# A change to a kernel

A Trainium2 kernel in raw Bass. Each change is traced through the code before it is run; then its result is given, and at the end why.

## The inputs

From the reference program:

~~~python
kernel_name = 'mk_gnn_preln_d4_gnn_r16_ca5f5a'
~~~

The reference program's inputs, by name, type and shape:

~~~text
x: float32 [6250, 128]
src: int32 [206250]
dst: int32 [206250]
edge_attr_10: float32 [206250, 10]
edge_weight: float32 [206250]
L0_gnn_weight: float32 [128, 128]
L0_gnn_bias: float32 [128]
L0_gnn_gamma: float32 [128]
L0_gnn_beta: float32 [128]
L1_gnn_Wq: float32 [128, 128]
L1_gnn_bq: float32 [128]
L1_gnn_Wk: float32 [128, 128]
L1_gnn_bk: float32 [128]
L1_gnn_Wv: float32 [128, 128]
L1_gnn_bv: float32 [128]
L1_gnn_We: float32 [128, 10]
L1_gnn_Wskip: float32 [128, 128]
L1_gnn_bskip: float32 [128]
L1_gnn_gamma: float32 [128]
L1_gnn_beta: float32 [128]
L2_gnn_W: float32 [128, 128]
L2_gnn_b: float32 [128]
L3_gnn_W: float32 [128, 128]
L3_gnn_W_self: float32 [128, 128]
~~~

## The kernel

This version passes the check below. Parts that the changes do not touch are left out, as marked.

~~~python
from contextlib import ExitStack
import concourse.bass as bass
from concourse import mybir
f32, bf16, i32, i16 = mybir.dt.float32, mybir.dt.bfloat16, mybir.dt.int32, mybir.dt.int16
ALU = mybir.AluOpType
ACT = mybir.ActivationFunctionType
AX = mybir.AxisListType
ENG = mybir.EngineType
P = 128
CH = 16
GR = 4
AR = 8
TABLES = 8
# ... lines 14 to 16 left out
def gnn_kernel(nc, x, src, dst, ea, ew, w0, b0, g0, be0, wq, bq, wk, bk, wv, bv, we, wskip, bskip,
               g1, be1, w2, b2, w3, wself, out):
    N, F = x.shape
    E = src.shape[0]
    ED = ea.shape[1]
    assert F == P
    W = (N + P - 1) // P
    NP = W * P
    T = (E + P - 1) // P
    assert T % GR == 0
    GN = T // GR + W - 1
    PB = (GN * GR + P - 1) // P
    PC = PB * P
# ... lines 30 to 33 left out
    FX = F + X1
# ... lines 35 to 38 left out
    assert FAR >= NP + P
    FULL = N // P
    REST = N - FULL * P
    BLK = [(b, min(4, W - b)) for b in range(0, W, 4)]
    NB = len(BLK)
    QB = [(b, min(3, W - b)) for b in range(0, W, 3)]
    NQ = len(QB)
    assert N % 2 == 0
    FW = N // 2
    FP = T + FW - 1
    NBK = (FP + 63) // 64
    FB = NBK // 2
    assert FB * P == FP and FP == NBK * 64
    FA = (FW + P - 1) // P
    J = 2 * W
    HB = 16
    NPL = NBK // 4
# ... lines 56 to 61 stand in the diff
    W1 = W + 1
    ROWS = P * W1
    def by_partition(t):
        return t.rearrange("(p w) f -> p w f", p=P)
    src_t, dst_all = dram("src_tiles", [PC, P], i32), dram("dst_tiles", [PC + 1, P], i32)
    dst_t = dst_all[0:PC, :]
    ew_t, ea_t = dram("weight_tiles", [PC, P], f32), dram("attr_tiles", [PC, P * ED], f32)
    ea_p = dram("attr_pairs", [PC, P * ED], f32)
    ea_x = dram("attr_parts", [GQ, XP, GR, P], bf16)
    q_d = dram("window_queries", [P, W, P], f32)
    x_d = dram("window_query_extras", [3, X1, NP], bf16)
    loc_p = dram("local_dst_pairs", [PC, P], bf16)
    win_d = dram("window_of_pair", [PC, 1], i16)
    table = dram("gather_table", [ROWS, F], f32)
# ... lines 76 to 82 stand in the diff
    ctx = ExitStack()
    with ctx:
        def sb(name, shape, dt=f32):
            return ctx.enter_context(nc.sbuf_tensor(name, shape, dt))
        def sem(name):
            return ctx.enter_context(nc.semaphore(name))
        X = sb("X", [P, W, F])
        NH = max(W * F, CH * FX + CH * P + GR * P + AR * FX)
        NR1 = max((3 * W * FX + 1) // 2, 5 * CH * P, 4 * PC, FB * 2 * P, (3 * W * P + 1) // 2, 2 * TABLES * 4 * P)
        hflat = sb("H", [P, NH])[:, :]
        H = hflat[:, 0:W * F].rearrange("p (w f) -> p w f", f=F)
        HT = sb("HT", [P, max(NP, 2 * P * ED + PC, 2 * PC, 3 * CH * P)])[:, :]
        accflat = sb("ACC", [P, max(W * FX, 2 * PC + FW + 1, 4 * PC, 3 * FP // 2)])[:, :]
        ACC = accflat[:, 0:W * FX].rearrange("p (w f) -> p w f", f=FX)
        r1 = sb("R1", [P, NR1])[:, :]
        R2 = sb("R2", [P, 2 * CH * P], f32)
        G = sb("G", [P, CH, FX])
        cols_pc = sb("cols_pc", [P, max(PC + 2 * GQ, (FP + J * HB) // 2)])[:, :]
# ... lines 101 to 103 left out
        l2 = sb("l2", [P, J * HB // 2 + 2 * P])[:, :]
# ... lines 105 to 111 left out
        ident = sb("ident", [P, P])
# ... lines 113 to 137 left out
        at = 2 * P * ED
# ... lines 139 to 159 left out
        at = P + 5
# ... lines 161 to 171 left out
        at = 0
# ... lines 173 to 179 left out
        at = (at + FA * FB + 1) // 2
# ... lines 181 to 217 left out
        at = 0
        GT = r1[:, at:at + 2 * GR * P].rearrange("p (u j e) -> p u j e", u=2, j=GR)
        at += 2 * GR * P
        GX = r1[0:XX, at:at + AR * GR * P // 2].bitcast(bf16).rearrange("p (u m) -> p u m", u=AR)
        at += AR * GR * P // 2
        masked = r1[:, at:at + 3 * GR * P].rearrange("p (k m) -> p k m", k=3)
        BEHIND = at + 3 * GR * P
        assert BEHIND <= NR1
        penalty = r2b[:, 2 * CH * P:4 * CH * P].rearrange("p (u j e) -> p u j e", u=2, j=CH)
        G_att = [G[:, :, :], hflat[:, 0:CH * FX].rearrange("p (j f) -> p j f", f=FX)]
        at = CH * FX
        locrow = hflat[:, at:at + CH * P].bitcast(bf16).rearrange("p (u m) -> p u m", u=2)
        at += CH * P
        ET = hflat[:, at:at + GR * P].rearrange("p (j n) -> p j n", n=P)
        at += GR * P
        sums = hflat[:, at:at + AR * FX].rearrange("p (j f) -> p j f", f=FX)
        assert at + AR * FX <= NH
# ... lines 235 to 237 left out
        EXT = r1[0:X1, 0:NP]
        FG = (FB + 3) // 4
        ew_rows = l2[:, 0:2 * 4 * P].rearrange("p (u j e) -> p u j e", u=2, j=4)
        w_parts = cols_pc[:, PC:PC + 3 * 2 * P].bitcast(bf16).rearrange("p (k m) -> p k m", k=3)
        at = FP + (NBK * W + 1) // 2
        w_rem = accflat[:, at:at + 4 * P]
# ... lines 244 to 252 stand in the diff
        hot_s2 = G[:, :, :].rearrange("p j f -> p (j f)")[:, 0:P * HB].bitcast(bf16).rearrange("p (u g j q) -> p u g j q", u=2, g=HB // 2, j=P)
        ramp2 = G[:, :, :].rearrange("p j f -> p (j f)")[:, P * HB:P * HB + P].bitcast(bf16).rearrange("p (j q) -> p j q", q=2)
        pieces = [r2b[:, k * J * HB:(k + 1) * J * HB] for k in range(5)] + [cols_pc.bitcast(bf16)[:, FP:FP + J * HB]]
# ... lines 256 to 262 stand in the diff
        for _ in range(7):
            pieces_a.append(accflat[:, at:at + J * HB // 2].bitcast(bf16).rearrange("p (g j q) -> p g j q", g=HB // 2, j=J))
            at += J * HB // 2
        hot_wa, hot_va = [pieces_a[0:3], pieces_a[3:6]], pieces_a[6]
        ramp_a = accflat[:, at:at + P].bitcast(bf16).rearrange("p (j q) -> p j q", q=2)
# ... lines 268 to 279 stand in the diff
        psum = ctx.enter_context(nc.psum_tensor("psum", [P, 8, 512], f32))
        def bank4(b):
            return psum[:, b, :].rearrange("p (k f) -> p k f", f=P)
        def dep(s):
            return psum[:, s // 3, (s % 3) * FX:(s % 3 + 1) * FX]
# ... lines 285 to 287 left out
        s_x = sem("x_loaded")
# ... lines 289 to 314 left out
        s_al = [sem(f"weighted_block_then_adjacency_loaded{k}") for k in range(3)]
# ... lines 316 to 352 left out
        s_use = sem("rows_used")
        s_z = sem("sums_ready")
        s_tr = sem("block_transposed")
        s_trc = sem("block_copied")
# ... lines 357 to 386 left out
        s_acc = sem("attention_added")
# ... lines 388 to 390 left out
        s_wo = sem("weighted_one_hots_written")
        s_wb = sem("weighted_adjacency_built")
# ... lines 393 to 399 stand in the diff
        s_ta = sem("sources_added")
        s_out = sem("output_stored")
        block = ctx.enter_context(nc.Block())
        TAIL = T * P - E
        assert 0 < TAIL and 0 < REST
        def fills(t, fill, m, end):
            for r0, r1_, c0 in [(T - 1, T, (P - TAIL) * m)] + [(r, min(r + P, end), 0) for r in range(T, end, P)]:
# ... lines 407 to 414 left out
        def load_windows(eng, first, n):
            return nc.values_load_multi_w_load_instructions(
                win[0:1, bass.ds(first, n)], engines=[eng], min_val=0, max_val=W - 1,
# ... lines 418 to 422 left out
        assert PC % CH == 0 and GN >= 2 * AR
        def slot(p):
            return G_att[p // CH % 2][:, p % CH, :]
        def load_places(first, n):
            return nc.values_load_multi_w_load_instructions(
                put[0:1, bass.ds(first, n)], engines=[ENG.SP], min_val=0, max_val=W + AR - 1,
                skip_runtime_bounds_check_because="a window's number, or one of the places after them")[1]
# ... lines 430 to 435 stand in the diff
                return []
            return [PRE_N + 16 * m + u for u in range(16) if 3 * NB * u // 16 + 1 == place_]
        def one_hots_before(n):
            return [(PRE_CH + 4 * m + j, k) for m in range(NPL) for j in range(4) for k in range(5)
                    if 4 * NB * m + 3 * NB * 4 * j // 16 + 1 - 10 + 2 * k == n]
        @block.sync
        def _(sp):
# ... lines 443 to 450 left out
            sp.dma_start(X[:, 0:FULL, :], x[0:FULL * P, :].rearrange("(w p) f -> p w f", p=P)).then_inc(s_x, 16)
            sp.dma_start(X[0:REST, FULL, :], x[FULL * P:N, :]).then_inc(s_x, 16)
# ... lines 453 to 508 left out
            sp.dma_start(keep_d, X[:, :, :]).then_inc(s_x, 16)
# ... lines 510 to 516 left out
            def load_attrs(m):
# ... lines 518 to 520 left out
                sp.dma_start(G_att[m // 2 % 2][:, h:h + CH // 2, F + 1:FX],
# ... lines 522 to 529 left out
                parts = ea_x[k].rearrange("r j e -> r (j e)").unsqueeze(0).broadcast_to([3, XP, GR * P])
                sp.dma_start(GX[:, k % AR, :], parts).then_inc(s_qw[k % AR], 16)
            def put_sums(k):
# ... lines 533 to 538 stand in the diff
                sp.wait_ge(s_qx, 2 * b + 2)
                sp.dma_start(x_d[:, :, w0_ * P:(w0_ + n) * P].rearrange("i a m -> a i m"), QX3[:, :, w0_ * P:(w0_ + n) * P]).then_inc(s_qd, 16)
            sp.wait_ge(s_att, 1)
# ... lines 542 to 546 left out
            def load_columns(i):
                o = columns_a if i < NPRE else columns2
                if i not in (0, 1, NPRE, NPRE + 1):
# ... lines 550 to 571 stand in the diff
                    if g % GR == 0:
                        places = load_places(g, GR)
                    put_sums(g)
                    if g % 4 == 0 and (g // 4 + 2) * GR < GN:
                        load_rows(g // 4 + 2)
                    if g % 2 == 1 and 2 * (g // 2 + 4) < GN:
                        load_attrs(g // 2 + 4)
# ... lines 579 to 596 stand in the diff
            sp.wait_ge(s_mo, 3 * NB)
            load_block(1)
            sp.wait_ge(s_h, 3)
            sp.dma_start(by_partition(table)[:, 0:W, :], H).then_inc(s_tab, 16)
            for i in range(2, NPRE):
                load_block(i)
                if i % 3 == 1 and 2 <= i // 3 + 1 < NPL:
                    load_columns(NPRE + i // 3 + 1)
# ... lines 605 to 607 left out
            for b in range(NBK):
                if b >= 3:
                    sp.wait_ge(s_ag, NBK + b - 2)
                sp.dma_start(adj3[b % 3].rearrange("p w c -> p (w c)"), adj_d[b]).then_inc(s_al[b % 3], 16)
# ... lines 612 to 614 left out
            sp.dma_start(out[0:FULL * P, :].rearrange("(w p) f -> p w f", p=P), X[:, 0:FULL, :]).then_inc(s_out, 16)
            sp.dma_start(out[FULL * P:N, :], X[0:REST, FULL, :]).then_inc(s_out, 16)
            sp.wait_ge(s_out, 32)
        @block.gpsimd
        def _(pool):
# ... lines 620 to 679 left out
            def add_nodes(l):
                for b in range(NBK):
                    first = pool.value_load(node0[0:1, b:b + 1], min_val=0, max_val=2 * FW - 2)
# ... lines 683 to 685 left out
                    pool.dma_start(agg_d[l][bass.ds(first, P), :], node_s[:, b % 2, :], accum_op=ALU.add).then_inc(s_pd, 16)
# ... lines 687 to 695 left out
            for p in range(GN * GR):
# ... lines 697 to 699 left out
                pool.indirect_dma_start(out=slot(p)[:, 0:F], out_offset=None, in_=table, in_offset=edge).then_inc(s_g[p // GR % 8], 16)
            pool.wait_ge(s_acc, GN)
            pool.wait_ge(s_tab, 48)
            for b in range(NBK):
                if b >= 2:
                    pool.wait_ge(s_tm, NB * (b - 1))
                nodes = bass.IndirectOffsetOnAxis(ap=nidx[:, b:b + 1], axis=0)
                pool.indirect_dma_start(out=h_node[:, b % 2, :], out_offset=None, in_=table, in_offset=nodes).then_inc(s_hx[b % 2], 16)
            add_nodes(1)
        @block.vector
        def _(v):
# ... lines 711 to 871 left out
            v.wait_ge(s_x, 32)
# ... lines 873 to 929 left out
            def pair_one_hots(q):
# ... lines 931 to 936 left out
                tt(hot_v[:, u], val_c[:, at].rearrange(twos, q=2).unsqueeze(2).broadcast_to([P, HB // 2, J, 2]),
                   ramp[:, 0:J, :].unsqueeze(1).broadcast_to([P, HB // 2, J, 2]), ALU.is_equal).then_inc(s_o1, 1)
# ... lines 939 to 982 left out
            for w0_, n in BLK:
                o = ACC[:, w0_:w0_ + n, 0:F]
                tt(o, o, dinv_b[:, w0_:w0_ + n, :], ALU.mult).then_inc(s_z, 1)
            v.wait_ge(s_z, NB)
            def batch_norm(l, use, gamma, beta):
# ... lines 988 to 990 left out
                step(ts(mean, total, -1.0 / N, None, ALU.mult))
                v.sem_inc(s_bnc, 1)
                v.wait_ge(s_bnq, l + 1)
                step(ts(dev, sq, 1.0 / N, BN_EPS, ALU.mult, ALU.add))
                v.sem_inc(s_bnv, 1)
                v.wait_ge(s_bns, l + 1)
                step(v.reciprocal(inv, dev))
                step(tt(inv, inv, gamma, ALU.mult))
# ... lines 999 to 1005 stand in the diff
                    if full:
                        o = X[:, w0_:w0_ + full, :]
                        ins = tt(o, o, bank4(4 + b % 2)[:, 0:full, :], ALU.add)
                    if full < n:
                        o = X[0:REST, FULL, :]
                        ins = tt(o, o, bank4(4 + b % 2)[0:REST, full, :], ALU.add)
# ... lines 1012 to 1025 left out
            step(ts(anew, same_w, -2.0 * NOTHING, NOTHING, ALU.mult, ALU.add))
            step(ts(stay, same_w, 2.0 * NOTHING, -NOTHING, ALU.mult, ALU.add))
# ... lines 1028 to 1046 left out
            v.wait_ge(s_trc, 2 * NB)
# ... lines 1048 to 1052 left out
            def mask_rows(c):
                v.wait_ge(s_lr[c % 2], 16 * (c // 2 + 1))
                ts(penalty[:, c % 2], pairs(locrow[:, c % 2, :]), row[:, 0:1], MASKED, ALU.not_equal, ALU.mult).then_inc(s_mem, 1)
            def hot_step(q, k):
# ... lines 1057 to 1072 left out
                elif k == 1:
                    if q >= 1:
                        v.wait_ge(s_wo, q)
                    tt(hv, columns[:, 0].rearrange(twos, q=2).unsqueeze(2).broadcast_to([P, HB // 2, J, 2]),
                       rp[:, 0:J, :].unsqueeze(1).broadcast_to([P, HB // 2, J, 2]), ALU.is_equal).then_inc(s_hv, 1)
                else:
                    if k == 2:
                        v.wait_ge(s_hv, q + 1)
                    ins = tt(hw[k - 2], hv, columns[:, k].rearrange(twos, q=2).unsqueeze(2).broadcast_to([P, HB // 2, J, 2]), ALU.mult)
# ... lines 1082 to 1086 left out
            for k in range(GN + 5):
                p, q = k - 1, k - 4
                if p in range(GN):
# ... lines 1090 to 1092 left out
                if q in range(GN):
                    v.wait_ge(s_use, q + 1)
                    v.wait_ge(s_c, q + 1)
                    if q:
                        v.wait_ge(s_acc, q)
# ... lines 1098 to 1104 stand in the diff
                        v.wait_ge(s_et, p - 2)
                    if p * GR % CH == 0:
# ... lines 1107 to 1113 left out
                    if k % 4 == 2 and (k // 4 + 1) * CH < GN * GR:
# ... lines 1115 to 1118 left out
                if k < 2 * PRE_CH:
                    for j in range(2) if k % 2 == 0 else range(2, 5):
                        hot_step(k // 2, j)
            v.wait_ge(s_acc, GN)
            den = lns[:, 0, :]
            for b, (w0_, n) in enumerate(BLK):
                c = next(c for c in range(4) if b < NB * (c + 1) // 4)
                if b == NB * c // 4:
                    at = slice(w0_, min(W, 4 * (NB * (c + 1) // 4)))
                    v.wait_ge(s_ea[c], 16 * len(range(c, (GN + 1) // 2, 4)) + 16)
# ... lines 1129 to 1131 left out
                tt(o, o, den[:, w0_:w0_ + n].unsqueeze(2).broadcast_to([P, n, FX]), ALU.mult).then_inc(s_agn, 1)
# ... lines 1133 to 1137 left out
            def add_sources(n):
                w0_, k = BLK[n % NB]
                o = HT[:, w0_ * P:(w0_ + k) * P]
                v.wait_ge(s_tm, n + 1)
# ... lines 1142 to 1151 left out
            def add_blocks(use):
                for b, (w0_, n) in enumerate(BLK):
                    v.wait_ge(s_mo, use * NB + b + 1)
                    o = X[:, w0_:w0_ + n, :]
                    tt(o, o, bank4(2 + b % 2)[:, 0:n, :], ALU.add).then_inc(s_moc, 1)
# ... lines 1157 to 1171 left out
        def _(t):
            def mm(o, lhs_t, rhs, start=True, stop=True):
                return nc.tensor.matmul(o, lhs_t, rhs, start=start, stop=stop)
# ... lines 1175 to 1178 left out
            nc.tensor.transpose(psum[0:X1, 5, 0:P], VX[:, :], ident[:, :]).then_inc(s_wt, 1)
            t.wait_ge(s_cmp, 1)
            mm(psum[:, 7, 0:1], ones[:, :], order).then_inc(s_cmps, 1)
            t.wait_ge(s_cmp, 2)
            t.wait_ge(s_wtc, 1)
            for b in range((W1F + 511) // 512):
# ... lines 1185 to 1187 left out
                last_ins = mm(o, ones[:, :], before_window[:, at], start=False)
            last_ins.then_inc(s_cmps, 1)
            t.wait_ge(s_cmp, 3)
            mm(psum[:, 7, 0:K1], fourth[:, :], cnt_k).then_inc(s_cmps, 1)
            t.wait_ge(s_fd, 1)
            for b in range(PB):
                last_ins = mm(psum[:, 6, 0:FA], tile_b[:, b, :], tile_a[:, b, :], start=b == 0, stop=b == PB - 1)
            last_ins.then_inc(s_hs, 1)
            t.wait_ge(s_fd, 2)
            mm(psum[:, 6, P:P + FA], until, hist, stop=False)
            mm(psum[:, 6, P:P + FA], ones[:, :], hist_x, start=False).then_inc(s_hs, 1)
            t.wait_ge(s_fd, 3)
            for a in range(FA):
                last_ins = mm(psum[:, 6, 2 * P:2 * P + FB], bnd_r[:, a, :], bnd_c[:, a, :], start=a == 0, stop=a == FA - 1)
            last_ins.then_inc(s_hs, 1)
            t.wait_ge(s_fd, 4)
            mm(psum[:, 6, 3 * P:3 * P + FB], until, step_at, stop=False)
            mm(psum[:, 6, 3 * P:3 * P + FB], ones[:, :], step_x, start=False).then_inc(s_hs, 1)
            t.wait_ge(s_fd, 6)
            for k in range(4):
                last_ins = mm(psum[:, 7, k * FB:(k + 1) * FB], spread[:, k, :], wof_f)
            last_ins.then_inc(s_hs, 1)
            PG = (PB + 3) // 4
            t.wait_ge(s_loc, 1)
            def to_columns(a, rows):
                for g in range(PG):
                    n = min(4, PB - 4 * g)
                    for j in range(n):
                        last_ins = nc.tensor.transpose(bank4(g)[:, j, :], rows[:, 4 * g + j, :], ident[:, :])
                    last_ins.then_inc(s_pt, 1)
# ... lines 1218 to 1222 left out
            for g in range((FB + 3) // 4):
# ... lines 1224 to 1226 left out
                for k, rows in enumerate((fine_dst, fine_src)):
                    for j in range(min(4, FB - 4 * g)):
                        last_ins = nc.tensor.transpose(bank4(2 * k + g % 2)[:, j, :], rows[:, 4 * g + j, :], ident[:, :])
                    last_ins.then_inc(s_ft, 1)
            t.wait_ge(s_fval, 2)
            for b in range(NBK):
                last_ins = mm(psum[:, 4, b:b + 1], in_pair[:, 64 * b:64 * b + 64, :].rearrange("p q d -> p (q d)"), ones_b[:, :])
            last_ins.then_inc(s_hs, 1)
            t.wait_ge(s_fval, 3)
            for b in range(NBK):
                last_ins = mm(psum[:, 5, 0:W], node_l[:, b, :], node_w[:, b, :], start=b == 0, stop=b == NBK - 1)
            last_ins.then_inc(s_deg, 1)
            t.wait_ge(s_dg, 1)
            def build(b, u):
# ... lines 1241 to 1245 left out
                for k in range(8):
                    q = 8 * (u % 2) + k
                    last_ins = mm(psum[:, 2 * (u % 2) + k // 4, k % 4 * P:k % 4 * P + J],
                                  hot_s[:, n // 2 % 2, q // 2, :, q % 2], hot_v[:, n // 2 % 2, q // 2, :, q % 2])
                last_ins.then_inc(s_bm, 1)
            def aggregate(l, b, block, windows):
                for w in windows:
                    last_ins = mm(psum[:, 4 + b % 2, 0:3 * F], block[:, w, :], H3[:, w, :, :].rearrange("p k f -> p (k f)"),
                                  start=w == 0, stop=w == W - 1)
                if w == W - 1:
                    last_ins.then_inc(s_ag, 1)
            def merge(l, b):
# ... lines 1258 to 1263 left out
                mm(psum[:, 6 + b % 2 * l, 0:F], merge_s[:, b % 2, :], sum_s[:, b % 2, :]).then_inc(s_mg, 1)
            def transposes(use, view, given=None, rows=P):
                t.wait_ge(s_trc, use * NB)
                for b, (w0_, n) in enumerate(BLK):
                    if given is not None:
                        t.wait_ge(given, b + 1)
                    if b >= 2:
                        t.wait_ge(s_trc, use * NB + b - 1)
                    for j in range(n):
                        last_ins = nc.tensor.transpose(bank4(b % 2)[0:rows, j, :], view(w0_ + j), ident[:, :])
                    last_ins.then_inc(s_tr, 1)
# ... lines 1275 to 1280 left out
            def transposes_back(l):
                t.wait_ge(s_bn, l + 1)
                for b, (w0_, n) in enumerate(BLK):
                    if b >= 2:
                        t.wait_ge(s_btc, l * NB + b - 1)
                    for j in range(n):
                        w = w0_ + j
                        m = min(P, N - w * P)
                        last_ins = nc.tensor.transpose(bank4(4 + b % 2)[0:m, j, :], HT[:, w * P:w * P + m], ident[:, :])
                    last_ins.then_inc(s_bt, 1)
            def turn_weights(g):
# ... lines 1292 to 1295 left out
                for j in range(n):
                    last_ins = nc.tensor.transpose(bank4(7)[:, j, :], ew_rows[:, g % 2, j, :], ident[:, :])
                last_ins.then_inc(s_ft, 1)
# ... lines 1299 to 1315 left out
            t.wait_ge(s_trc, NB)
# ... lines 1317 to 1321 left out
            t.wait_ge(s_trc, 2 * NB)
            products(1, lambda bank, w, n: mm(psum[:, bank, 0:n * P], WT[:, 0, :], HT[:, w * P:(w + n) * P]))
            t.wait_ge(s_moc, 2 * NB)
            for b, (w0_, n) in enumerate(BLK):
# ... lines 1326 to 1328 left out
                mm(psum[:, 4 + b % 2, 0:n * P], C[:, 0:F], QT[:, w0_ * P:(w0_ + n) * P])
                mm(psum[0:X1, 6 + b % 2, 0:n * P], C[:, F:FX], QT[:, w0_ * P:(w0_ + n) * P]).then_inc(s_q, 1)
# ... lines 1331 to 1333 left out
            def build_weighted(n):
                beside = n < PRE_N
# ... lines 1336 to 1340 left out
                if n >= 2:
                    t.wait_ge(s_we, n - 1 if beside else max(PRE_N, n - 2))
                for k in range(4):
                    r = 4 * i + k
                    for part in range(3):
# ... lines 1346 to 1360 stand in the diff
                    if k >= 4:
                        t.wait_ge(s_etc, k - 3)
                    for j in range(GR):
                        last_ins = nc.tensor.transpose(bank4(5)[:, j, :], masked[:, (k - 3) % 3, j * P:(j + 1) * P], ident[:, :])
# ... lines 1365 to 1370 stand in the diff
                        t.wait_ge(s_min, k - 2)
                    t.wait_ge(s_qw[(k - 1) % AR], 48 * ((k - 1) // AR + 1))
                    o = psum[:, 3 + (k - 1) % 2, :]
                    mm(o, extras[(k - 1) % AR], GX[:, (k - 1) % AR, :], stop=False)
                    last_ins = mm(o, queries[:, (k - 1) % AR, :], GT[:, (k - 1) % 2, :, :].rearrange("p j e -> p (j e)"), start=False)
                    last_ins.then_inc(s_row, 1)
                if k in range(GN):
# ... lines 1378 to 1380 left out
                    for j in range(GR):
                        last_ins = nc.tensor.transpose(bank4(0)[:, j, :], slot(GR * k + j)[:, 0:F], ident[:, :])
# ... lines 1383 to 1388 stand in the diff
            def attention_out(bank, w, n):
                nodes = slice(w * P, (w + n) * P)
                o = psum[:, bank, 0:n * P]
# ... lines 1392 to 1430 stand in the diff
                    o = bank4(bank)[:, j, :]
                    mm(o, HT[:, (w + j) * P:(w + j + 1) * P], WT[:, 3, :], stop=False)
                    ins = mm(o, ones[0:1, :], b2row[:, :], start=False)
# ... lines 1434 to 1436 left out
            for b in range(NBK + 1):
                if b < NBK:
                    t.wait_ge(s_al[b % 3], 16 * (len(range(b % 3, NPRE, 2)) * (b % 3 < 2) + b // 3 + 1))
# ... lines 1440 to 1449 left out
            t.wait_ge(s_trc, 6 * NB)
            def plain_out(bank, w, n):
                for j in range(n):
                    o = bank4(bank)[:, j, :]
# ... lines 1454 to 1458 left out
        def _(act):
            def activation(o, a, f, **kw):
                return nc.scalar.activation(o, a, f, **kw)
# ... lines 1462 to 1468 left out
            act.dma_start(C[:, F + 1:FX], we).then_inc(s_w, 16)
# ... lines 1470 to 1475 left out
            activation(WT[:, :, :], bank4(6), ACT.Copy).then_inc(s_wtc, 1)
            def layer_norm(l):
                act.wait_ge(s_lnc, l + 1)
                activation(HT[:, 0:NP], hflat[:, 0:NP], ACT.Square).then_inc(s_lnq, 1)
# ... lines 1480 to 1482 left out
            for g in range((FB + 3) // 4):
                n = min(4, FB - 4 * g)
                act.wait_ge(s_ft, 2 * g + 2)
                activation(sl_c[:, 4 * g * P:(4 * g + n) * P], psum[:, 2 + g % 2, 0:n * P], ACT.Copy).then_inc(s_fts, 1)
            act.wait_ge(s_dg, 1)
            activation(dinv[:, :], dinv[:, :], ACT.Sqrt).then_inc(s_dgr, 1)
            def copy_nodes(l, b):
# ... lines 1490 to 1493 left out
                activation(node_s[:, b % 2, :], psum[:, 6 + b % 2 * l, 0:F], ACT.Copy).then_inc(s_me, 1)
            def attr_high(k):
# ... lines 1496 to 1498 left out
                activation(ea_parts[:, 0, 1:X1, :], rows_ea[:, k % 2, :].rearrange("p (e a) -> p a e", a=ED), ACT.Copy).then_inc(s_ahm, 1)
            def attr_middle(k):
                act.wait_ge(s_arl, 2 * k + 1)
                activation(ea_parts[:, 1, 1:X1, :], ea_rem, ACT.Copy).then_inc(s_ahm, 1)
            def weights_high(g):
# ... lines 1504 to 1507 left out
                activation(w_parts[:, 0, 0:n], psum[:, 7, 0:n], ACT.Copy).then_inc(s_fts, 1)
            act.wait_ge(s_h, 1)
            activation(H3[:, :, 0, :], H, ACT.Copy).then_inc(s_hhi, 1)
            for b in range(NBK + 2):
                for u in range(8):
# ... lines 1513 to 1518 left out
                    if b < NBK:
# ... lines 1520 to 1524 left out
                        activation(adj[:, b % 2, :, 16 * u:16 * u + 16].rearrange("p w (q d) -> p w q d", d=2),
                                   units.rearrange("p q (d w) -> p w q d", d=2), ACT.Copy).then_inc(s_ev, 1)
                    if u == 5 and b >= 2:
                        copy_nodes(0, b - 2)
            def copy_blocks(use, o, rows=P):
                for b, (w0_, n) in enumerate(BLK):
                    act.wait_ge(s_tr, use * NB + b + 1)
                    activation(o[:, w0_ * P:(w0_ + n) * P], psum[0:rows, b % 2, 0:n * P], ACT.Copy).then_inc(s_trc, 1)
            def sum_products(use, o, func, bias):
                for b, (w0_, n) in enumerate(BLK):
                    end = min((w0_ + n) * P, N)
# ... lines 1536 to 1542 left out
            def batch_norm(l, func, scratch):
                act.wait_ge(s_bnc, l + 1)
                activation(scratch[:, 0:N], HT[:, 0:N], ACT.Square, bias=bns[:, 1:2], accum_out=bns[:, 2:3]).then_inc(s_bnq, 1)
# ... lines 1546 to 1548 left out
                activation(HT[:, 0:N], HT[:, 0:N], func, bias=bns[:, 5:6], scale=bns[:, 4:5]).then_inc(s_bn, 1)
            copy_blocks(0, HT)
            sum_products(0, HT, ACT.Identity, cols[:, 0:1])
# ... lines 1552 to 1556 left out
            copy_blocks(1, HT)
            use_products(1, QT, ACT.Identity, cols[:, 7:8], -SCALE)
            for b, (w0_, n) in enumerate(BLK):
                act.wait_ge(s_q, b + 1)
                activation(QX3[:, 0, w0_ * P:(w0_ + n) * P], psum[0:X1, 6 + b % 2, 0:n * P], ACT.Copy).then_inc(s_qh, 1)
                activation(QT[:, w0_ * P:(w0_ + n) * P], psum[:, 4 + b % 2, 0:n * P], ACT.Copy).then_inc(s_qh, 1)
            act.wait_ge(s_att, 1)
            act.wait_ge(s_qd, 32 * NB)
            oldm, newm, dif, corr = (att[:, k, :] for k in range(4))
            def copy_weighted(n):
# ... lines 1567 to 1585 stand in the diff
                        act.wait_ge(s_use, k - 3)
                    activation(ET, bank4(5), ACT.Copy).then_inc(s_etc, 1)
                if k - 2 in range(GN):
# ... lines 1589 to 1591 left out
                    activation(e, e, ACT.Exp, bias=newm[:, p % CH:p % CH + 1], scale=-1.0).then_inc(s_exp, 1)
                    act.wait_ge(s_dif, p + 1)
                    activation(corr[:, p % CH:p % CH + 1], dif[:, p % CH:p % CH + 1], ACT.Exp).then_inc(s_c, 1)
# ... lines 1595 to 1605 stand in the diff
            batch_norm(1, ACT.Identity, AGT)
            layer_norm(2)
            act.wait_ge(s_h, 3)
# ... lines 1609 to 1620 stand in the diff
            act.wait_ge(s_h, 4)
            activation(H3[:, :, 0, :], H, ACT.Copy).then_inc(s_hhi, 1)
            for b in range(NBK):
                copy_nodes(1, b)
            copy_blocks(4, HT)
# ... lines 1626 to 1630 left out
def kernel(**inputs):
# ... lines 1632 to 1637 left out
    for name in _INS:
        a = _np.ascontiguousarray(inputs[name])
        arrays[f"in_{name}_dram"] = a
        args.append(nc.dram_tensor(f"in_{name}_dram", a.shape, _mybir.dt.from_np(a.dtype), kind="ExternalInput").ap())
    shape = inputs["x"].shape
# ... lines 1643 to 1646 left out
~~~

## The check

Each version is built for the chip and then run in the instruction-level simulator with its race detector on. The run must end, and the outputs must be finite and agree with the reference within bounds. A version can fail by a data race, a semaphore race, a deadlock, NaN or inf, wrong values, a read of memory that it has not written, or a refusal by the build. The simulator fills memory that was never written with NaN and refuses most reads of bytes that still belong to an earlier tile. The race detector takes semaphore waits and drains, with what follows from them, as order. Queue order serves between TensorE's matmuls and transposes, except in the row-tile case below; on another engine it does not order a compute instruction's write after an earlier compute instruction's read, whatever the distance. It also counts as data races, when nothing orders them, two engines on one PSUM bank and 32-partition quadrant, reads included; two matmuls from different row tiles of one tiling mode into one bank and quadrant; and two Pool instructions in which different Q7 cores both read or both write the same 16 partitions, the cores being counted from each operand's start partition. A wait on an engine's compute instruction covers its earlier compute instructions. Most reads of SBUF or PSUM bytes last written under another tensor's name are refused, padding included.

## Change 1, to the kernel above

~~~diff
--- before.py
+++ after.py
@@ -56,6 +56,8 @@
     NPRE = NBK - NPL
     PRE_CH = NPRE * 4
     PRE_N = PRE_CH * 4
+    PRE_T = NPRE * NB
+    HALVES = (NB + 1) // 2
     AK = W + 2
     def dram(name, shape, dt):
         return nc.dram_tensor(name, shape, dt).ap()
@@ -76,7 +78,7 @@
     tile_rows = dram("tile_rows", [PC, 2 * P], i32)
     adj_d = dram("adjacency_blocks", [NBK, P, W * P], bf16)
     cols_d = dram("pair_columns", [P, 5, FP], bf16)
-    keep_d = dram("nodes_kept", [P, W, F], f32)
+    keep_d, turned_d = dram("nodes_kept", [P, W, F], f32), dram("turned_nodes_kept", [P, NP], f32)
     bw_d = dram("weighted_blocks", [NPRE, P, W * P], f32)
     sums_d = dram("attention_sums", [(W + AR) * P, FX], f32)
     agg_d = [dram(f"node_sums{l}", [AK * P, F], f32) for l in range(2)]
@@ -244,9 +246,6 @@
         assert at + 4 * P <= accflat.shape[1] and PC + 6 * P <= cols_pc.shape[1]
         BW_load = [o[:, 0:NP] for o in (accflat, r1)]
         BW_here = hflat[:, 0:NP]
-        def weighted(b):
-            o = BW_here if b % 4 == 3 else BW_load[(b // 4 * 3 + b % 4) % 2]
-            return o.rearrange("p (c w) -> p c w", w=W)
         at = NP
         by_node = r1[:, at:at + 3 * 4 * P].rearrange("p (u m) -> p u m", u=3)
         assert at + 3 * 4 * P <= NR1 and FP // 2 + J * HB // 2 <= cols_pc.shape[1] and 5 * J * HB <= 4 * CH * P
@@ -256,7 +255,7 @@
         hot_w = [[o.rearrange("p (g j q) -> p g j q", g=HB // 2, j=J) for o in pieces[3 * u:3 * u + 3]] for u in range(2)]
         hot_v2 = l2[:, 0:J * HB // 2].bitcast(bf16).rearrange("p (g j q) -> p g j q", g=HB // 2, j=J)
         h_node = l2[:, J * HB // 2:J * HB // 2 + 2 * P].rearrange("p (u f) -> p u f", u=2)
-        built_in_x = X[:, :, :].rearrange("p w f -> p (w f)")
+        blocks = [X[:, :, :].rearrange("p w f -> p (w f)"), HT[:, 0:NP]]
         columns2 = cols_pc[:, 0:320].bitcast(bf16).rearrange("p (u k q) -> p u k q", u=2, k=5)
         at = 0
         pieces_a = []
@@ -268,12 +267,13 @@
         at += P
         columns_a = accflat[:, at:at + 320].bitcast(bf16).rearrange("p (u k q) -> p u k q", u=2, k=5)
         at += 320
-        built = [accflat[:, at:at + J * HB]] + [built_in_x[:, k * J * HB:(k + 1) * J * HB] for k in range(4)]
-        assert at + J * HB <= accflat.shape[1]
+        staged = [accflat[:, at:at + 8 * P]]
+        assert at + 8 * P <= accflat.shape[1]
         at = BEHIND
         hot_sa = r1[:, at:at + P * HB].bitcast(bf16).rearrange("p (u g j q) -> p u g j q", u=2, g=HB // 2, j=P)
         at += P * HB
-        assert at <= NR1 and 4 * J * HB <= W * F
+        staged += [r1[:, at + k * 8 * P:at + (k + 1) * 8 * P] for k in range(3)]
+        assert at + 3 * 8 * P <= NR1 and 4 * J * HB == NP == W * F
         H3T = r1[:, 0:NP]
         AGT = hflat[:, 0:NP]
         unordered = sb("unordered", [P, 1], i32)
@@ -393,7 +393,7 @@
         s_we = sem("weighted_adjacency_copied")
         s_hx = [sem("weight_or_node_rows_gathered0"), sem("weight_or_node_rows_gathered1")]
         s_pc = [sem("pair_columns_loaded0"), sem("pair_columns_loaded1")]
-        s_bst = [sem(f"weighted_pairs_stored{k}") for k in range(5)]
+        s_bst = [sem(f"turned_windows_stored{k}") for k in range(4)]
         s_tt = sem("sources_turned")
         s_te = sem("turned_sources_copied")
         s_tm = sem("sources_multiplied")
@@ -430,6 +430,14 @@
         COLS_READY = 16 * (2 + FG)
         def block_of(i):
             return i // 3 * 4 + i % 3 if i < NPRE else 4 * (i - NPRE) + 3
+        def step_of_turn(i, g):
+            return 8 * i + 11 + 8 * g // NB
+        def turns_in(k):
+            i0 = max(0, (k - 18) // 8)
+            return [(i, g) for i in range(i0, min(NPRE, i0 + 3)) for g in range(NB) if step_of_turn(i, g) == k]
+        STEPS = max(GN + 5, step_of_turn(NPRE - 1, NB - 1) + 1)
+        def place_of(t):
+            return NB * (4 * (t // NB) + 3) + t % NB
         def builds_after(n):
             m, place_ = n // (4 * NB), n % (4 * NB)
             if m >= NPL:
@@ -533,6 +541,8 @@
                 sp.wait_ge(s_acc, k + 1)
                 sp.dma_start(sums_d.rearrange("(w n) f -> n w f", n=P)[:, bass.ds(places[k % GR], 1), :].rearrange("n a f -> n (a f)"),
                              sums[:, k % AR, :]).then_inc(s_fl[k % AR], 16)
+            sp.wait_ge(s_trc, 2 * NB)
+            sp.dma_start(turned_d, HT[:, 0:NP]).then_inc(s_x, 16)
             for b, (w0_, n) in enumerate(BLK):
                 sp.wait_ge(s_qh, 2 * b + 2)
                 sp.dma_start(q_d[:, w0_:w0_ + n, :], QK[:, w0_:w0_ + n, :]).then_inc(s_qd, 16)
@@ -550,22 +560,24 @@
                     sp.wait_ge(s_wo, 4 * i - 4)
                 b = block_of(i)
                 sp.dma_start(o[:, i % 2], cols_d[:, :, 64 * b:64 * b + 64]).then_inc(s_pc[i % 2], 16)
-            def store_built(c):
-                sp.wait_ge(s_we, 4 * c + 4)
-                at = slice(c % 4 * J * HB, (c % 4 + 1) * J * HB)
-                sp.dma_start(bw_d[c // 4][:, at], built[c % 5]).then_inc(s_bst[c % 5], 16)
+            def store_turned(i, h):
+                first, end = 8 * P * h, min(NP, 8 * P * (h + 1))
+                c = HALVES * i + h
+                sp.wait_ge(s_te, NB * i + min(NB, 2 * h + 2))
+                sp.dma_start(bw_d[i][:, first:end], staged[c % 4][:, 0:end - first]).then_inc(s_bst[c % 4], 16)
             for i in range(2):
                 load_columns(i)
             sp.wait_ge(s_axw, 16 * GR * PB)
             AHEAD = 8
-            for k in range(GN + AHEAD):
+            for k in range(STEPS + AHEAD):
                 if k < GN:
                     if k % GR == 0:
                         numbers = load_windows(ENG.SP, k, GR)
                     load_queries(k)
                 g = k - AHEAD
-                if k % 2 == 1 and (k - 9) // 2 in range(PRE_CH):
-                    store_built((k - 9) // 2)
+                for i, g in turns_in(k - 6):
+                    if g % 2 == 1 or g == NB - 1:
+                        store_turned(i, g // 2)
                 if k % 8 == 6 and 2 <= (k + 2) // 8 < NPRE:
                     load_columns((k + 2) // 8)
                 if g in range(GN):
@@ -579,18 +591,20 @@
             for k in range(AR):
                 sp.wait_ge(s_fl[k], 16 * len(range(k, GN, AR)))
             sp.wait_ge(s_wb, PRE_N)
-            for k in range(5):
-                sp.wait_ge(s_bst[k], 16 * len(range(k, PRE_CH, 5)))
-            sp.dma_start(X[:, :, :], keep_d).then_inc(s_x, 16)
+            for k in range(4):
+                sp.wait_ge(s_bst[k], 16 * len(range(k, HALVES * NPRE, 4)))
+            sp.wait_ge(s_tt, PRE_T)
             for c in range(4):
                 w0_, w1_ = 4 * (NB * c // 4), min(W, 4 * (NB * (c + 1) // 4))
                 sp.dma_start(ACC[:, w0_:w1_, :], sums_d[w0_ * P:w1_ * P, :].rearrange("(w n) f -> n w f", n=P)).then_inc(s_ea[c], 16)
             sp.wait_ge(s_acc, GN)
+            sp.dma_start(HT[:, 0:NP], turned_d).then_inc(s_x, 16)
+            sp.dma_start(X[:, :, :], keep_d).then_inc(s_x, 16)
             for i in (NPRE, NPRE + 1):
                 load_columns(i)
             def load_block(i):
                 if i >= 2:
-                    sp.wait_ge(s_tt, NB * (block_of(i - 2) + 1))
+                    sp.wait_ge(s_tm, NB * (block_of(i - 2) + 1))
                 sp.dma_start(BW_load[i % 2], bw_d[i]).then_inc(s_al[i % 2], 16)
             sp.wait_ge(s_trc, 4 * NB)
             load_block(0)
@@ -999,7 +1013,7 @@
                 step(v.scalar_tensor_tensor(shift, mean, inv, beta, ALU.mult, ALU.add))
                 v.sem_inc(s_bna, 1)
                 if l == 1:
-                    v.wait_ge(s_x, 64)
+                    v.wait_ge(s_x, 96)
                 for b, (w0_, n) in enumerate(BLK):
                     v.wait_ge(s_bt, l * NB + b + 1)
                     full = n if w0_ + n < W else n - 1
@@ -1098,7 +1112,7 @@
                     if q >= AR:
                         v.wait_ge(s_fl[q % AR], 16 * (q // AR))
                     v.scalar_tensor_tensor(sums[:, q % AR, :], sums[:, (q - 1) % AR, :], corr[:, q % CH:q % CH + 1],
-                                           psum[:, 6 + q % 2, 0:FX], ALU.mult, ALU.add).then_inc(s_acc, 1)
+                                           psum[:, 6, 0:FX], ALU.mult, ALU.add).then_inc(s_acc, 1)
                 if p in range(GN):
                     v.wait_ge(s_row, p + 1)
                     if p >= 3:
@@ -1346,15 +1360,25 @@
                         last_ins = mm(psum[:, bank, k * P:k * P + J], hs[:, q % 2, r // 2, :, r % 2],
                                       hw[q % 2][part][:, r // 2, :, r % 2], start=part == 0, stop=part == 2)
                 last_ins.then_inc(s_wb, 1)
-            for k in range(GN + 5):
+            def turn_beside(i, g):
+                w0_, n = BLK[g]
+                if g == 0:
+                    t.wait_ge(s_we, 16 * i + 16)
+                t.wait_ge(s_te, NB * i + g)
+                o = blocks[i % 2].rearrange("p (c w) -> p c w", w=W)
+                for j in range(n):
+                    last_ins = nc.tensor.transpose(bank4(7)[:, j, :], o[:, :, w0_ + j], ident[:, :])
+                last_ins.then_inc(s_tt, 1)
+            for k in range(STEPS):
+                turns = turns_in(k)
                 if k - 4 in range(GN):
                     t.wait_ge(s_etc, k - 3)
                     if k % 2 == 0:
                         t.wait_ge(s_ea[(k - 4) // 2 % 4], 16 * ((k - 4) // 8 + 1))
-                    if k >= 6:
-                        t.wait_ge(s_acc, k - 5)
+                    if k >= 5:
+                        t.wait_ge(s_acc, k - 4)
                     for j in range(GR):
-                        last_ins = mm(psum[:, 6 + k % 2, 0:FX], ET[:, j, :], slot(GR * (k - 4) + j), start=j == 0, stop=j == GR - 1)
+                        last_ins = mm(psum[:, 6, 0:FX], ET[:, j, :], slot(GR * (k - 4) + j), start=j == 0, stop=j == GR - 1)
                     last_ins.then_inc(s_use, 1)
                 if k - 3 in range(GN):
                     t.wait_ge(s_exp, k - 2)
@@ -1365,6 +1389,8 @@
                     last_ins.then_inc(s_et, 1)
                 if 2 * k - 5 in range(PRE_N):
                     build_weighted(2 * k - 5)
+                for i, g in turns[0:1]:
+                    turn_beside(i, g)
                 if k - 1 in range(GN):
                     t.wait_ge(s_gt, k)
                     if k >= 3:
@@ -1383,6 +1409,8 @@
                     last_ins.then_inc(s_t, 1)
                 if 2 * k - 4 in range(PRE_N):
                     build_weighted(2 * k - 4)
+                for i, g in turns[1:2]:
+                    turn_beside(i, g)
             transposes(2, lambda w: ACC[:, w, 0:F], s_agn)
             transposes(3, lambda w: ACC[:, w, F:FX], rows=X1)
             t.wait_ge(s_trc, 4 * NB)
@@ -1392,39 +1420,45 @@
                 mm(o, WT[:, 1, :], AGT[:, nodes], stop=False)
                 mm(o, VXT[:, :], EXT[:, nodes], start=False, stop=False)
                 return mm(o, WT[:, 2, :], HT[:, nodes], start=False)
+            t.wait_ge(s_x, 96)
             products(2, attention_out)
             transposes_back(1)
             t.wait_ge(s_h, 3)
             t.wait_ge(s_btc, 2 * NB)
             def turn(n):
                 w0_, k = BLK[n % NB]
-                b = n // NB
-                if n % NB == 0 and b % 4 == 3:
-                    t.wait_ge(s_we, PRE_N + 16 * (b // 4 + 1))
-                elif n % NB == 0:
-                    i = b // 4 * 3 + b % 4
-                    t.wait_ge(s_al[i % 2], 16 * (i // 2 + 1))
-                if n >= 2:
-                    t.wait_ge(s_te, n - 1)
+                m = n // NB // 4
+                c = NB * m + n % NB
+                if n % NB == 0:
+                    t.wait_ge(s_we, PRE_N + 16 * m + 16)
+                t.wait_ge(s_te, PRE_T + max(0, c - 1))
+                o = BW_here.rearrange("p (c w) -> p c w", w=W)
                 for j in range(k):
-                    last_ins = nc.tensor.transpose(bank4(3 + n % 2)[:, j, :], weighted(b)[:, :, w0_ + j], ident[:, :])
+                    last_ins = nc.tensor.transpose(bank4(3 + c % 2)[:, j, :], o[:, :, w0_ + j], ident[:, :])
                 last_ins.then_inc(s_tt, 1)
             def send(n):
                 w0_, k = BLK[n % NB]
                 b = n // NB
                 if n % NB == 0:
                     t.wait_ge(s_hx[b % 2], 16 * sum(min(4, FB - 4 * h) for h in range(b % 2, FG, 2)) + 16 * (b // 2 + 1))
-                t.wait_ge(s_te, n + 1)
+                if b % 4 == 3:
+                    c = NB * (b // 4) + n % NB
+                    t.wait_ge(s_te, PRE_T + c + 1)
+                    weights = by_node[:, c % 3, 0:k * P]
+                else:
+                    i = b // 4 * 3 + b % 4
+                    if n % NB == 0:
+                        t.wait_ge(s_al[i % 2], 16 * (i // 2 + 1))
+                    weights = BW_load[i % 2][:, w0_ * P:(w0_ + k) * P]
                 if n >= 3:
                     t.wait_ge(s_ta, n - 2)
-                mm(psum[:, 5 + n % 3, 0:k * P], h_node[:, b % 2, :], by_node[:, n % 3, 0:k * P]).then_inc(s_tm, 1)
+                mm(psum[:, 5 + n % 3, 0:k * P], h_node[:, b % 2, :], weights).then_inc(s_tm, 1)
             for n in range(NB * NBK):
-                turn(n)
-                if n > 0:
-                    send(n - 1)
+                if (n + 1) // NB % 4 == 3 and n + 1 < NB * NBK:
+                    turn(n + 1)
+                send(n)
                 for m in builds_after(n):
                     build_weighted(m)
-            send(NB * NBK - 1)
             t.wait_ge(s_ta, NB * NBK)
             def scattered_out(bank, w, n):
                 for j in range(n):
@@ -1567,19 +1601,28 @@
                 act.wait_ge(s_wb, n + 1)
                 units = bank4(1 + n % 2 if n < PRE_N else n % 3)[:, :, 0:J]
                 if n < PRE_N:
-                    c, i = n // 4, n % 4
-                    if n == 4:
-                        act.wait_ge(s_x, 48)
-                    if i == 0 and c >= 5:
-                        act.wait_ge(s_bst[c % 5], 16 * (c // 5))
-                    o = built[c % 5][:, i * 4 * J:(i + 1) * 4 * J]
+                    m, i = n // 16, n % 16
+                    if n == 0:
+                        act.wait_ge(s_x, 64)
+                    if i == 0 and m >= 2:
+                        act.wait_ge(s_tt, NB * (m - 1))
+                    o = blocks[m % 2][:, i * 4 * J:(i + 1) * 4 * J]
                 else:
                     m, i = (n - PRE_N) // 16, (n - PRE_N) % 16
                     if i == 0 and m >= 1:
-                        act.wait_ge(s_tt, 4 * NB * m)
+                        act.wait_ge(s_tt, PRE_T + NB * m)
                     o = BW_here[:, i * 4 * J:(i + 1) * 4 * J]
                 activation(o.rearrange("p (q m) -> p q m", m=J), units, ACT.Copy).then_inc(s_we, 1)
-            for k in range(GN + 4):
+            def copy_turned_beside(i, g):
+                n = BLK[g][1] * P
+                c = HALVES * i + g // 2
+                act.wait_ge(s_tt, NB * i + g + 1)
+                if g % 2 == 0 and c >= 4:
+                    act.wait_ge(s_bst[c % 4], 16 * (c // 4))
+                at = g % 2 * 4 * P
+                activation(staged[c % 4][:, at:at + n], psum[:, 7, 0:n], ACT.Copy).then_inc(s_te, 1)
+            for k in range(STEPS):
+                turns = turns_in(k)
                 if k - 3 in range(GN):
                     act.wait_ge(s_et, k - 2)
                     if k >= 4:
@@ -1595,11 +1638,20 @@
                 for n in (2 * k - 6, 2 * k - 5):
                     if n in range(PRE_N):
                         copy_weighted(n)
+                    if n % 2 == 0:
+                        for i, g in turns_in(k - 1)[1:2]:
+                            copy_turned_beside(i, g)
+                for i, g in turns[0:1]:
+                    copy_turned_beside(i, g)
                 if k in range(GN):
                     act.wait_ge(s_t, k + 1)
                     if k >= 2:
                         act.wait_ge(s_row, k - 1)
                     activation(GT[:, k % 2], bank4(0), ACT.Copy).then_inc(s_gt, 1)
+            for i, g in turns_in(STEPS - 1)[1:2]:
+                copy_turned_beside(i, g)
+            for k in range(4):
+                act.wait_ge(s_bst[k], 16 * len(range(k, HALVES * NPRE, 4)))
             copy_blocks(2, AGT)
             copy_blocks(3, EXT, rows=X1)
             sum_products(2, HT, ACT.Relu, cols[:, 4:5])
@@ -1609,12 +1661,14 @@
             act.wait_ge(s_tab, 48)
             def copy_turned(n):
                 k = BLK[n % NB][1]
-                act.wait_ge(s_tt, n + 1)
-                if n >= 3:
-                    act.wait_ge(s_tm, n - 2)
-                activation(by_node[:, n % 3, 0:k * P], psum[:, 3 + n % 2, 0:k * P], ACT.Copy).then_inc(s_te, 1)
+                c = NB * (n // NB // 4) + n % NB
+                act.wait_ge(s_tt, PRE_T + c + 1)
+                if c >= 3:
+                    act.wait_ge(s_tm, place_of(c - 3) + 1)
+                activation(by_node[:, c % 3, 0:k * P], psum[:, 3 + c % 2, 0:k * P], ACT.Copy).then_inc(s_te, 1)
             for n in range(NB * NBK):
-                copy_turned(n)
+                if (n + 1) // NB % 4 == 3 and n + 1 < NB * NBK:
+                    copy_turned(n + 1)
                 for m in builds_after(n):
                     copy_weighted(m)
             layer_norm(3)
~~~

### Trace

1. The hunks in order.
- New PRE_T = NPRE*NB and HALVES; new DRAM `turned_d`; `weighted` removed; `blocks` = X flat and HT[:, 0:NP].
- `staged`: one slot of 8*P floats in ACC, three in R1 after `hot_sa`. `built` is gone. `s_bst` goes from 5 to 4 semaphores.
- Helpers `turns_in`, `STEPS`, `place_of`.
- SP: store HT to `turned_d` on s_x; `store_turned` replaces `store_built`; restores of HT and X come after `s_acc >= GN`; `load_block` waits s_tm.
- Vector: s_x 64 becomes 96; the sums read bank 6 only.
- PE: `turn_beside` in bank 7; the sums matmul stays in bank 6; `send` takes loaded blocks directly.
- ACT: `copy_weighted` targets `blocks`; `copy_turned_beside` added; `copy_turned` runs for every fourth block.

2. Sizes. `4 * J * HB == NP == W * F`: J = 2W and HB = 16 give 128W = NP, and F = 128. A block is `[P, NP]`, viewed `(c w)` with c = 128. Unit n writes 4*J = 8W columns, and 16 units fill 128W. That agrees with the `s_we >= 16*i+16` wait. The asserts on ACC and R1 cover the staged slots. 8*P floats is 4 KiB a slot.

3. s_x counts. Before the change: two loads (32), `keep_d` store (48), X reload (64). After: loads 32, keep 48, turned store 64, HT reload 80, X reload 96. ACT `n == 0` waits 64. Could 64 be met by other increments? The keep store and the turned store can both be in flight, yet 64 needs all four full. The reloads are issued after `s_wb >= PRE_N` and `s_acc >= GN`; the s_bst waits before them need every s_te, hence ACT past its 64 wait. The 32 wait precedes the keep store as in the passing code. PE and Vector wait for 96, the total. This closes.

4. HT as a block buffer. Who reads HT[:, 0:NP] when ACT writes block 1 at n = 16? HT was written by `copy_blocks(1, HT)`, and `products(1,...)` on PE reads it before any build. ACT's `act.wait_ge(s_q, b + 1)` follows those products, since QT comes from them. The store's read is covered by s_x 64. The turned store waits `s_trc >= 2*NB`, the copies into HT.
Does other HT data survive past the attention start? HT also carries scratch (`2 * P * ED + PC`, `3 * CH * P`), and `at = 2 * P * ED` views are left out. Those lines are not seen; attribute splitting ends earlier, while `copy_blocks(0, HT)` already overwrites 0:NP. Views beyond NP are untouched.

5. Deadlock on SP: the turned store sits before the QX stores and waits s_trc 2*NB, which ACT raises before its s_qh increments. PE products need nothing from SP then. Fine.

6. The turn schedule. step_of_turn(i, g) = 8i + 11 + 8g//NB. Block i units 16i..16i+15 are built with `2k-5` and `2k-4`: n = 15 has 2k-5 = 15, k = 10. Turn g = 0 of block 0 is at k = 11 and waits s_we >= 16. ACT copies n = 2k-6, 2k-5: n = 15 at k = 10. So the wait is met by an ACT step before k = 11. For block i, n = 16i+15 at k = 8i+10, always one before.
Turns in one step: 8g//NB; if NB > 16, more than two g share a step and `[1:2]` drops some. With overlap of i and i+1: offsets lie in 0..7, so blocks do not overlap and two a step allow NB <= 16. W = 4*NB at most. For i0 = (k-18)//8: step k with i needs 8i+11 <= k <= 8i+18, so i >= (k-18)/8 rounded up, and floor gives one less or equal; i0..i0+2 covers i. Good.

7. PE order within step k: build_weighted(2k-5), turns[0], GT matmul, transposes of k, build_weighted(2k-4), turns[1]. PE `turn_beside` waits `s_te >= NB*i+g`: all earlier turns copied. ACT order in step k: ET copy, exp and corr, then for n = 2k-6: copy_weighted, then turns_in(k-1)[1:2]; for n = 2k-5: copy_weighted; then turns[0], then the GT copy.
Test k = 11 with two turns in it. PE turns[0] waits s_te 0, passes. ACT copies turns[0] in step 11 after copy_weighted(16), copy_weighted(17). PE n = 17 is built at k = 11 (2k-5 = 17), before turns[0]. Good. PE turns[1] at k = 11 waits s_te >= 1 from ACT's turns[0] copy; ACT's step 11 up to that point needs s_et, s_use, s_min and s_dif for earlier groups, s_wb, and the turn's own s_tt. ET copy is `k-3`, waiting `s_et >= k-2` which PE raises earlier in step k. No cycle. ACT copies turns[1] of k = 11 at step 12 after copy_weighted(18), which PE built at 2k-4 = 18, k = 11, before turns[1]. PE turns[0] at k = 12 waits for that; ACT reaches it in step 12 after `s_et` of p = 9, which PE's step 12 raises before turns[0]. Good.

8. `build_weighted(n)` waits `s_we >= n-1` when beside. At k = 12 PE builds n = 19, needing s_we >= 18, that is copy of n = 17 in ACT step 11. Fine. PE builds n = 20 at k = 12 and needs s_we 19, copy n = 18 in ACT step 12, ahead of turns[1] of step 11. Fine.

9. Buffer reuse: ACT n = 32 (m = 2) waits s_tt >= NB*1. n = 32 is copied at k = 19 as 2k-6. Block 0's last turn is at 11 + 8(NB-1)//NB = 18 at most. If it is turns[1] of step 18, PE does it at k = 18 before step 19. Good. That wait also covers the read of X by PE turns. Block 1 goes into HT from n = 16.

10. s_tt and s_te order: sequence numbers NB*i+g run in order over steps, one engine each. Final totals are PRE_T. ACT after the loop does turns_in(STEPS-1)[1:2]; STEPS includes the last turn. For the last step's turns[1], the trailing loop covers it. If STEPS = GN+5 is larger, turns_in is empty. If step STEPS-2's turns[1] exists, ACT's step STEPS-1 covers it: the `n % 2 == 0` test uses 2k-6, even, outside the range check. Good.

11. STEPS against range guards: ACT ran GN+4 before and now STEPS; every part is guarded by `in range(GN)`, `in range(PRE_N)` or `turns_in`. Vector keeps GN+5 with hot_step for k < 2*PRE_CH; is GN+5 enough? PRE_CH = 4*NPRE, so 8*NPRE steps; unchanged by this edit. Left out is any assert; the passing code built the same hot rows.

12. SP: store_turned at `turns_in(k-6)`. The loop variable `g` is rebound: `g = k - AHEAD`, then `for i, g in turns_in(k - 6):` overwrites g, and afterwards `if g in range(GN):` uses g. Is that a fault? In the SP hunk the context is:
`g = k - AHEAD`; `for i, g in turns_in(k - 6): if g % 2 == 1 ...`; `if k % 8 == 6 ...`; `if g in range(GN):` with `places = load_places(g, GR)`, `put_sums(g)`, `load_rows`, `load_attrs`. Python's for statement binds in the enclosing function, so g is the last turn's g after the loop whenever turns_in(k-6) is non-empty.

13. Run it. k = 17: turns_in(11) holds (0, 0) at least, g = 0 or 1 afterwards in place of 17-8 = 9. put_sums is then called with 0 again (or 1), and never with 9. For NB = 8, k = 17..24 give g = 0..7 in place of 9..16. put_sums(0) waits `s_acc >= 1`, satisfied, and sends `sums[:, 0, :]` to places[0] on s_fl[0]; sums 9 to 16 are not stored. For other NB the same form holds: only a step without a turn keeps its g. NB >= 8 puts a turn in every step of 8i+11..8i+18; smaller NB in some.

14. The consequence. Also skipped: load_rows(g//4+2) and load_attrs(g//2+4) for the right g, and repeated ones for small g. For NB = 8, at k = 18, g = 1 calls load_attrs(4) again. Real g = 9 should have issued load_attrs(8), g = 12 load_rows(5). With g = 0 the repeats are load_rows(2) and load_places(0, GR).
Counts on s_fl: Vector at q >= AR waits `s_fl[q%8] >= 16*(q//8)`. q = 16 needs s_fl[0] 32: the repeated put_sums(0) supplies it, if g = 0 occurs. A repeated store reads sums slot 0, which q = 8 rewrites. The wait of put_sums(0) is s_acc >= 1, so the store is unordered against Vector's write at q = 8.

15. Which failure comes first? Repeated put_sums(0) at k = 17: SP has already passed put_sums(8) at k = 16, which waited `s_acc >= 9`, covering q = 8's write. So the read of slot 0 sees q = 8's sums with an order, and Vector's q = 16 waits s_fl[0] >= 32: increments came from put_sums(0) and put_sums(8), already 32 before the repeat. But Vector's q = 9 write to slot 1 may run while a repeated put_sums(1) reads it, with no ordering: s_acc is the only tie, and its needed value is long passed. Vector's q = 16 also depends on rows and attributes SP must still load.

16. Repeated load_attrs and load_rows. At g = 1 (k = 18, NB = 8) load_attrs(4) writes `G_att[m // 2 % 2]` half again and bumps its s_ea; at k = 20, g = 3, load_attrs(5). Semaphores s_ea[4 % 4 = 0] count 16 a load: PE waits `16*((k-4)//8+1)`, so the count is met by the wrong load. load_attrs(8) uses the same slot and semaphore class. Attribute values for pairs of m = 8.. are then of m = 4, so the sums become wrong if the run ends. But totals differ: SP's end waits `s_fl[k] >= 16*len(range(k, GN, AR))`. Over k = 17..24 the number of put_sums calls is unchanged, though the residues shift: for NB = 8, these steps have g 0..7, a residue set 0..7, replacing 9..16, residues 1..7,0. Counts per window match for NB = 8. For other NB, g such as 1,3,5 can give unequal residues, and a wait on s_fl[k] may then never be met.

17. For NB = 8, `load_rows` gets g = 0 and 4 in k = 17..24 (loads 2 and 3 again) in place of 12 and 16 (loads 5 and 6). Rows 5 and 6 would not arrive; Vector's mask_rows waits on s_lr, whose counts the repeats do supply. With NB = 4, residues are uneven: turns at offsets 0,2,4,6 give g 0..3, leaving k = 18, 20.. correct; put_sums residues then break: s_fl[1] loses g = 9 and s_fl[0] gains. Vector's q = 17 needs s_fl[1] >= 32, which only put_sums(1), put_sums(9) give; put_sums(9) was lost, so later repeats alone could fill it. k = 19 has g = 1, filling s_fl[1]. Then g = 11 is lost, filled at k = 21 by 2? No: s_fl[3] is filled at k = 23 by g = 3; s_fl[5] for g = 13 is lost at k = 21 and not refilled by 0..3. q = 21 needs s_fl[5] >= 32, which does not come, so Vector, PE, ACT and SP stop there at the latest.

18. Remaining places. The bank moves: bank 7 for turns against `psum[:, 6 + b % 2...]` q banks before, which precede. The sums use bank 6 with `s_acc >= k-4` so each write follows the previous read; at k = 5 it is s_acc >= 1, the read of p = 0. Good. The late `turn`/`send` path has `s_te >= PRE_T + max(0, c-1)` and consistent place_of. `load_block` now waits s_tm for reads of BW_load by PE. These close.

19. Forecast. The rebinding of `g` in SP's loop is certain for any NB and hits the rows, attributes and stored sums. A hang is the likeliest first failure: SP's later waits use `s_acc`, and lost put_sums or loads leave a count unmet, unless NB is such that residues balance. Next come a race on the sums or attribute slots and wrong values. The edit is expected to fail.

Verdict before the run: it deadlocks (chance of passing: 4 in 100).

### Result

The version failed with a data race.

~~~text
RaceCondition: Single-core race (core 0)
WRITE(G) without proper synchronization with prior op READ(G) which is PE instruction #9399, but this WRITE is only synchronized with PE instructions through #9360. The current op is SDMA packets on HWDGE queue of SP (qSPDynamicHW) engines 0,1,2,3,4,5,6,7,8,9,10,11,12,13,14,15 (#339 on engine 0).
Prior Instruction I-46266 :  PE Matmult wait:S[attention_added]>=9 out=[dt.float32@psum_set+3072:[[4096, 128], [1, 139]]] in=[dt.float32@G_set+556:[[2224, 128], [1, 139]], dt.float32@H_set+4272:[[6272, 128], [1, 128]]] start_tensor_calc=True stop_tensor_calc=False tile_size=(128, 128) tile_position=(0, 0) 
Current Instruction I-803 :  SP DMACopy wait:S[rows_used]>=2 out=[dt.float32@G_set+129:[[2224, 128], [139, 8], [1, 10]]] in=[dt.float32@attr_pairs_set+40960:[[10, 128], [1280, 8], [1, 10]]] queue=qSPDynamicHW mode=Copy oob_is_err=True cce_op=AluOpType.bypass single_packet=False ant_dge_precooked=True  update:S[attrs_loaded_then_sums_back0]+=16
~~~

## Trying a fix

Steps 12 and 16 found it. Row 40960/1280 = 32 is `load_attrs(4)`, repeated behind `rows_used>=2`; the read with `attention_added>=9` is group 9's sums matmul at `slot(36)`, G offset 4*139 = 556. Renaming the turn variable restores `g`; no other printed turn loop rebinds a name used later.

~~~diff
--- before.py
+++ after.py
@@ -576,7 +576,7 @@
                     load_queries(k)
                 g = k - AHEAD
-                for i, g in turns_in(k - 6):
-                    if g % 2 == 1 or g == NB - 1:
-                        store_turned(i, g // 2)
+                for i, turned in turns_in(k - 6):
+                    if turned % 2 == 1 or turned == NB - 1:
+                        store_turned(i, turned // 2)
                 if k % 8 == 6 and 2 <= (k + 2) // 8 < NPRE:
                     load_columns((k + 2) // 8)
~~~

With `g` left at `k - AHEAD`, each sum, row block and attribute block is handled once, so `load_attrs(4)` no longer follows into slots group 9 reads. H's row of 6272 gives W = 49 and NB = 13, at most two turns a step. The `s_bst`, `s_te`, `s_x` and `s_tm` counts close. What remains is the risk of a fault this one hid, such as a left-out user of HT or R1. Chance of passing: 77 in 100.

The patched version passed the check.

The pass bears out the forecast: with `g` left alone, no access that the run checks is unordered, and the counts named do close, though the patched version was not run on a chip. The patch cures the fault. It adds no wait and gives up no part of the change. The forecast's doubt about left-out users of HT or R1 did not come true.

## Why change 1 failed

The rule that decides the case is the checker's: a DMA write must be ordered against every other access of its destination, here after PE's read for group 9. `rows_used` >= 2 covers groups 0 and 1, the only readers that a first `load_attrs(4)` has to follow. Before the change each index was issued once, from `g = k - AHEAD`, so that wait was enough. For a repeat it was met long before and orders nothing against the slots' new readers.

A chip would be harmed: this repeat rewrites equal bytes, but by the code group 10's sums are never stored, and s_fl[2] lacks an increment that `v.wait_ge(s_fl[q % AR], 16 * (q // AR))` needs at q = 18 (not run).

The trace in hindsight. Steps 12 and 13 found the rebinding; the ranking in steps 16 to 19 went wrong. Step 16 followed the repeated `load_attrs(4)` only through semaphore counts and never asked which PE read of those bytes was still open. `slot(p)` shows it: pairs 32 to 39 are groups 8 and 9. SP at k = 17 has `s_acc` >= 9 from `put_sums(8)`, the same value on which PE's group 9 starts, and `s_te` >= 2 from `store_turned(0, 0)`, which reaches only into PE's step 12, while group 9's sums are in step 13. The repeat is unordered with that read, and this comes before the count at q = 18 fails.

Step 15 did see a race of this sort, on the sums slot, but step 19 ranked it behind a hang. Step 17 took the hang from NB = 4. With NB = 13 the final `g` values for k = 17 to 24 are 1, 3, 4, 6, 8, 9, 11, 12. Residues 2, 5 and 7 are missing there, so a later hang, first at q = 18, is likely, not run.

Step 13's claim that `put_sums` is never called with 9 is false for NB = 13, since k = 22 ends with `g` = 9; group 10 is the first one lost. Step 14 was false in claiming a race with q = 8 and in saying that the repeated `put_sums(0)` supplies the count that q = 16 needs; step 15 corrected both. The patched version has neither the race nor the lost stores.

To carry over. When an inserted Python loop reuses a name that later lines still read, trace each repeated DMA against the accesses of its source and destination that its waits do not order, as well as each lost one through the semaphore counts.
